# A change to a kernel

A Trainium2 kernel in raw Bass. Each change is traced through the code before it is run; then its result is given, and at the end why.

## The inputs

From the reference program:

~~~python
kernel_name = 'mk_conv_attn_hybrid_d2_conv_nhwc512_r4_12e8d4'
~~~

The reference program's inputs, by name, type and shape:

~~~text
x: float32 [8, 16, 16, 128]
L0_conv_Wf: float32 [128, 16]
L0_conv_bf: float32 [16]
L0_conv_Wg: float32 [128, 16]
L0_conv_bg: float32 [16]
L0_conv_Wh: float32 [128, 16]
L0_conv_bh: float32 [16]
L0_conv_Wv: float32 [16, 128]
L0_conv_bv: float32 [128]
L0_conv_gamma: float32 []
L1_attn_v: float32 [128, 1]
L1_attn_W1: float32 [128, 128]
L1_attn_W2: float32 [128, 128]
L1_attn_W3: float32 [128, 128]
L1_ffn_Wr: float32 [8, 128]
L1_ffn_br: float32 [8]
L1_ffn_W1: float32 [8, 128, 256]
L1_ffn_b1: float32 [8, 256]
L1_ffn_W2: float32 [8, 256, 128]
L1_ffn_b2: float32 [8, 128]
~~~

## The kernel

This version passes the check below. Parts that the changes do not touch are left out, as marked.

~~~python
from contextlib import ExitStack
import numpy as np
import concourse.bass as bass
from concourse import mybir
F32 = mybir.dt.float32
BF16 = mybir.dt.bfloat16
F16 = mybir.dt.float16
I32 = mybir.dt.int32
U32 = mybir.dt.uint32
ALU = mybir.AluOpType
ACT = mybir.ActivationFunctionType
AX_X = mybir.AxisListType.X
P = 128
B = 8
S = 256
D = 128
DH = 16
WIN = 5
OLD = WIN - 1
HALF = S // P
TS = 16
TILES = S // TS
E = 8
HID = 256
HH = HID // P
UNITS = E * HH
LEAD = 7
# ... lines 28 to 34 stand in the diff
WARM = 384
ALONE = 448
BURST = 512
NODES = 64
NODE_H = (np.log(22.0) - np.log(1e-8)) / (NODES - 1)
def node_constants():
    a = np.exp(np.log(1e-8) + NODE_H * np.arange(NODES)).astype(np.float32)
    h = np.float32(NODE_H)
    return a, h, float(np.sum(float(h) * np.tanh(a.astype(np.float64))))
def shape_constants():
    a, h, _ = node_constants()
    c = np.zeros((P, 2 * P + 1 + E + W4), np.float32)
    c[:, 0:P] = np.eye(P)
    c[0:NODES, P:2 * P] = h * np.float32(WS)
# ... lines 49 to 51 left out
    for j in range(OLD):
        c[:, 2 * P + 1 + E + j * B:2 * P + 1 + E + (j + 1) * B] = np.log(OLD - j) * WS
    return c
def build(nc, x, Wf, bf, Wg, bg, Wh, bh, Wv, bv, gamma, v, W1, W2, W3, Wr, br, F1, b1, F2, b2, consts, out):
# ... lines 56 to 58 left out
    with ExitStack() as ctx:
        def sb(name, shape, dt=F32):
            return ctx.enter_context(nc.sbuf_tensor(name, shape, dt))
        def pair(name, shape, dt=F32):
            return [sb(f"{name}{i}", shape, dt) for i in range(2)]
        def sem(name):
            return ctx.enter_context(nc.semaphore(name))
        bank = [ctx.enter_context(nc.psum_tensor(f"bank{i}", [P, 512], F32)) for i in range(8)]
        cst = sb("cst", [P, 2 * P + 1 + E + W4])
        ident = cst[:, 0:P]
# ... lines 69 to 79 left out
        def parts(name, n):
            return [sb(f"{name}_{i}", [P, n], F16) for i in range(2)]
        w2p, w3p, w13p, vp, nvp, wrp = (parts(n, P if n != "wrp" else E) for n in ("w2p", "w3p", "w13p", "vp", "nvp", "wrp"))
        f1p = parts("f1p", E * HID)
        wfg = sb("wfg", [P, 48])
        wh = sb("wh", [P, DH])
        bfg = sb("bfg", [48, 1])
        bhc = sb("bhc", [DH, 1])
        gam = sb("gam", [DH, 1])
        wv = sb("wv", [DH, P])
        bvc = sb("bvc", [P, 1])
# ... lines 91 to 93 left out
        f1 = sb("f1", [P, E, HID])
# ... lines 95 to 98 left out
        neghalf = sb("neghalf", [P, HALF])
        x_tok = sb("x_tok", [P, B * HALF, D])
        xT = sb("xT", [P, B, S])
        fT = sb("fT", [DH, B, S])
        gT = sb("gT", [DH, B, S])
        hh = sb("hh", [P, B * HALF, DH])
        nmax = pair("nmax", [P, HALF])
        esum = pair("esum", [P, HALF])
        rsum = pair("rsum", [P, HALF])
# ... lines 108 to 121 stand in the diff
        th = pair("th", [P, W5, 2])
        GF = pair("GF", [P, W4])
        Z = pair("Z", [NODES, W4])
        DE = pair("DE", [P, W5, 2])
        CC = pair("CC", [P, W5 + B, 2])
        C16 = pair("C16", [P, B, 2], F16)
        R2 = pair("R2", [P, B], F16)
        yh = sb("yh", [P, B])
        ybuf = pair("ybuf", [P, TS, B])
        t2T = sb("t2T", [P, B, TS])
# ... lines 132 to 137 left out
        xnT = [pair(f"xnT{i}_", [P, P], F16) for i in range(2)]
# ... lines 139 to 150 left out
        ones16 = sb("ones16", [P, BURST], F16)
# ... lines 152 to 160 left out
        psA = bank[0:2]
        psS = bank[2:4]
        psH = bank[4]
        psO = bank[5:7]
        psT = bank[7]
# ... lines 166 to 169 left out
        ones_set = sem("ones_set")
        pads, init = sem("pads"), sem("init")
        xt_ps, xt_sb, xt_sb_act, fg_ps, f_sb, g_sb, hh_ps, hh_sb = (
            sem(n) for n in ("xt_ps", "xt_sb", "xt_sb_act", "fg_ps", "f_sb", "g_sb", "hh_ps", "hh_sb"))
        wt_ps, wt_sb = sem("wt_ps"), sem("wt_sb")
        sc_ps, mx_done, exp_done, rs_done, pn_done = (sem(n) for n in ("sc_ps", "mx_done", "exp_done", "rs_done", "pn_done"))
        pt_ps, pt_sb, cx_ps, cx_sb, o_ps, t1_done = (sem(n) for n in ("pt_ps", "pt_sb", "cx_ps", "cx_sb", "o_ps", "t1_done"))
        tk_ps, bst_done, bmv_done, bve_done, brs_done, bnm_done = (
# ... lines 178 to 183 stand in the diff
        t1_ready = sem("t1_ready")
        tf_ready = sem("tf_ready")
        t2_ready = sem("t2_ready")
        score_ready = sem("score_ready")
        th_ready = sem("th_ready")
        th_rest_ready = sem("th_rest_ready")
# ... lines 190 to 195 left out
        y_ready = sem("y_ready")
# ... lines 197 to 215 left out
        def bc(ap, n=WIN):
            return ap.unsqueeze(1).to_broadcast([P, n, B])
        def in5(ap):
            return ap.rearrange("p (w b) -> p w b", b=B)
        def over_tiles(tile, tail):
            for k in range(TILES):
                tile(k, TS * k, TS, True)
            tail()
        PREV, LAST = TS * (TILES - 2), TS * (TILES - 1)
        LAST_PAR = (TILES - 1) % 2
        DONE = TS * TILES
# ... lines 227 to 229 left out
        tail_hidden = [psA[0], psA[1], psH]
# ... lines 231 to 233 left out
        def experts_step(k, base, i, last):
# ... lines 235 to 237 left out
            unit = expert = None
            if i >= LEAD and has:
                unit = (j % 2, jb, i - LEAD)
            if i < LEAD and has2:
                unit = (j2 % 2, jb2, i - LEAD + UNITS)
# ... lines 243 to 246 left out
            return ((j % 2, jb) if has else None), unit, expert
        @block.sync
        def _(sp):
# ... lines 250 to 259 left out
            sp.dma_start(f1[:, :, :], F1.rearrange("e d h -> d e h")).then_inc(ld_ffn, 16)
            sp.dma_start(f2[:, :, :], F2.rearrange("e (u p) d -> p (e u) d", p=P)).then_inc(ld_ffn, 16)
            def store(j, base):
                end = base + TS
                sp.wait_ge(acc_done, end)
                sp.wait_ge(b2_done, end)
                sp.dma_start(out_dram[:, base:base + TS, :], acc[j % 2][:, :]).then_inc(stored, 16)
            for j in range(TILES):
                store(j, j * TS)
# ... lines 269 to 282 stand in the diff
            pool.wait_ge(pads, 7)
            for b in range(B):
                pool.wait_ge(bve_done, b + 1)
                pool.tensor_tensor(brs[b % 2][:, :], bve[b % 2][:, :], neghalf[:, :], ALU.pow).then_inc(brs_done, 1)
            def tile(k, base, steps, chain):
                early, _, _ = experts_step(k, base, 0, k > TILES)
# ... lines 289 to 296 stand in the diff
                    pool.wait_ge(ve_done, jb + TS)
                    pool.tensor_tensor(mrs[:, :], mve[:, :], neghalf[:, 0:1], ALU.pow).then_inc(rstd_done, TS)
                    pool.wait_ge(rstd_done, jb + TS)
                    pool.wait_ge(copied, jb + TS)
                    pool.tensor_scalar(xn[:, :], acc[par][:, :], mmv[:, 0:1], mrs[:, 0:1], ALU.subtract, ALU.mult
                                       ).then_inc(xn_done, TS)
# ... lines 303 to 309 left out
                    pool.tensor_tensor(mask[:, :], mask0[:, :], mask1[:, :], ALU.add).then_inc(mask_done, TS)
                    pool.wait_ge(ul_done, jb + TS)
                    pool.tensor_scalar(u1[:, :], ul[:, :], 1.0, 1.0, ALU.mult, ALU.add).then_inc(u1_done, TS)
                    pool.wait_ge(u1_done, jb + TS)
                    pool.wait_ge(r2_done, jb + TS)
                    pool.tensor_tensor(el[:, :], u1[:, :], r2[:, :], ALU.mult).then_inc(el_done, TS)
                    pool.wait_ge(mask_done, jb + TS)
                    pool.wait_ge(el_done, jb + TS)
                    pool.tensor_tensor(rprob[:, :], el[:, :], mask[:, :], ALU.mult).then_inc(prob_done, TS)
                    pool.wait_ge(es_done, jb + TS)
                    pool.tensor_tensor(ers[:, :], es[:, :], negone[:, :], ALU.pow).then_inc(ers_done, TS)
# ... lines 321 to 326 stand in the diff
        @block.scalar
        def _(act):
            act.dma_start(wfg[:, 0:DH], Wf).then_inc(ld_attn, 16)
            act.dma_start(wfg[:, 32:32 + DH], Wg).then_inc(ld_attn, 16)
            act.dma_start(bfg[0:DH, :], bf.rearrange("(p o) -> p o", o=1)).then_inc(ld_attn, 16)
            act.dma_start(bfg[32:32 + DH, :], bg.rearrange("(p o) -> p o", o=1)).then_inc(ld_attn, 16)
            act.dma_start(wh[:, :], Wh).then_inc(ld_attn, 16)
            act.dma_start(wv[:, :], Wv).then_inc(ld_attn, 16)
            for g in (1, 3):
                act.wait_ge(xt_ps, g + 1)
                act.copy(xT[:, 2 * g:2 * g + 2, :].rearrange("p b s -> p (b s)"), bank[g][:, :]).then_inc(xt_sb_act, 1)
            def copy_g(c):
                act.wait_ge(ld_attn, 16 * 6)
# ... lines 340 to 348 stand in the diff
                    act.wait_ge(pt_ps, b - 1)
                for u in range(HALF):
                    act.activation(prob[b % 2][:, u, :], bank[b % 2][:, u * S:(u + 1) * S], ACT.Exp,
                                   bias=nmax[b % 2][:, u:u + 1], accum_out=esum[b % 2][:, u:u + 1]).then_inc(exp_done, 1)
            def copy_probT(b):
                act.wait_ge(pt_ps, b + 1)
                if b >= 2:
                    act.wait_ge(cx_ps, b - 1)
                act.copy(probT[b % 2][:, :, :].rearrange("p j n -> p (j n)"), bank[2 + b % 2][:, :]).then_inc(pt_sb, 1)
            def normalise(b):
                act.wait_ge(bnm_done, b + 1)
                act.wait_ge(brs_done, b + 1)
                if b >= 2:
                    act.wait_ge(ht_ps, b - 1)
                for u in range(HALF):
                    act.activation(hn[b % 2][:, u, :], bank[6][:, u * P:(u + 1) * P], ACT.Identity,
# ... lines 365 to 383 stand in the diff
                    copy_hT(i - 4)
                if 0 <= i - 3 < B:
                    normalise(i - 3)
            def tanh_of_item(p):
                act.activation(Tf[p][:, :], psA[p][:, 0:W5], ACT.Tanh, scale=1 / WS).then_inc(tf_ready, 1)
                act.activation(Tp[0][p][:, :], psA[p][:, 0:W5], ACT.Tanh, scale=1 / WS).then_inc(t1_ready, 1)
            def gelu_of_unit(jb, u):
# ... lines 391 to 396 stand in the diff
            act.activation(GF[1][0:NODES, :], Z[1][:, :], ACT.Tanh, bias=half_nodes, scale=half_nodes).then_inc(f_ready, 1)
            def tile(k, base, steps, chain):
                for i in range(steps):
                    first = k == 0 and i == 0
                    n = base + i
                    p = (i - 1) % 2
                    early, unit, _ = experts_step(k, base, i, k > TILES)
                    if chain and not first:
                        act.wait_ge(projected, n + 1)
                        tanh_of_item(p)
# ... lines 407 to 412 stand in the diff
                            act.wait_ge(dl_done, jb + TS)
                            act.activation(ul[:, :], dl[:, :], ACT.Tanh, scale=0.5).then_inc(ul_done, TS)
                    if chain and not first:
                        act.wait_ge(score_ready, n)
                        act.activation(th[p][:, 0:B, 1], psS[p][:, 0:B], ACT.Tanh, bias=-K0 / 2, scale=0.5 / WS
                                       ).then_inc(th_ready, 1)
                        act.activation(th[p][:, B:W4, 1], psS[p][:, B:W4], ACT.Tanh, bias=-K0 / 2, scale=0.5 / WS
                                       ).then_inc(th_rest_ready, 1)
                        act.activation(GF[p][:, 0:W4 - B], psS[p][:, B:W4], ACT.Relu, bias=K0 * WS, scale=-1.0
# ... lines 422 to 424 left out
                    if early and i == 1:
# ... lines 426 to 428 left out
                        act.copy(acc[par][:, :], psT[:, 0:P]).then_inc(copied, TS)
                    if early and i == 3:
                        act.wait_ge(xn_ps, jb + TS)
                        act.copy(xnT[0][par][:, :], psT[:, 0:P]).then_inc(xnT_done, TS)
                    if early and i == 8:
                        act.wait_ge(ul_done, jb + TS)
                        act.activation(rl[:, :], ul[:, :], ACT.Identity, bias=1.0, scale=-1.0).then_inc(rl_done, TS)
                    if chain and not first:
                        act.wait_ge(z_ready, n + 1)
                        act.wait_ge(g_ready, n + 1)
                        act.activation(GF[p][0:NODES, :], Z[p][:, :], ACT.Tanh, bias=half_nodes, scale=half_nodes).then_inc(f_ready, 1)
            def tail():
                def gelu(t):
                    jb, u = tail_units[t]
                    act.wait_ge(up_ps, jb + u + 1)
                    act.activation(hidt[t % 3][:, :], tail_hidden[t % 3][:, 0:P], ACT.Gelu, bias=b1T[:, u:u + 1], scale=1 / WS
# ... lines 445 to 450 left out
                act.copy(acc[LAST_PAR][:, :], psT[:, 0:P]).then_inc(copied, TS)
# ... lines 452 to 454 left out
                act.copy(xnT[0][LAST_PAR][:, :], psT[:, 0:P]).then_inc(xnT_done, TS)
                for t in range(FRESH, len(tail_units)):
                    gelu(t)
                    if t == FRESH + 1:
                        act.wait_ge(dl_done, DONE)
                        act.activation(ul[:, :], dl[:, :], ACT.Tanh, scale=0.5).then_inc(ul_done, TS)
                        act.wait_ge(ul_done, DONE)
                        act.activation(rl[:, :], ul[:, :], ACT.Identity, bias=1.0, scale=-1.0).then_inc(rl_done, TS)
# ... lines 463 to 471 stand in the diff
            def project_fg(c):
                pe.wait_ge((xt_sb, xt_sb_act)[c % 2], c // 2 + 1)
                if c == 0:
                    pe.wait_ge(ld_attn, 16 * 6)
                    pe.wait_ge(prep, 1)
# ... lines 477 to 491 stand in the diff
            def scores(b):
                pe.wait_ge(f_sb, b // 2 + 1)
                pe.wait_ge(g_sb, b // 2 + 1)
                if b < 2:
# ... lines 496 to 501 stand in the diff
                mm.then_inc(sc_ps, 1)
            def transpose_prob(b):
# ... lines 504 to 509 stand in the diff
                                          prob[b % 2][:, u, j * P:(j + 1) * P], ident)
# ... lines 511 to 519 stand in the diff
                mm.then_inc(cx_ps, 1)
            def project_out(b):
                pe.wait_ge(cx_sb, b + 1)
# ... lines 523 to 556 stand in the diff
                    context(i - 2)
                if i == B + 3:
# ... lines 559 to 568 stand in the diff
            pe.wait_ge(pads, 3)
            pe.wait_ge(h1_done, B)
            pe.wait_ge(h2_done, B)
            pe.wait_ge(exp_done, 2 * B)
            pe.wait_ge(split, SPLITS)
            pe.wait_ge(vws, 1)
            PRODUCTS = [(0, 0), (0, 1), (1, 0)]
            ALL_PRODUCTS = PRODUCTS + [(1, 1)]
            FIRST_PART, SECOND_PART = [(0, 0), (1, 0)], [(0, 1), (1, 1)]
            def product(out, weight, data, start, stop, which=PRODUCTS):
                for n, (i, j) in enumerate(which):
                    mm = pe.matmul(out, weight[i], data[j], start=(start and n == 0),
                                   stop=(stop and n == len(which) - 1))
                return mm
            w2w, w3w, w13w, nvw = ([t[:, :] for t in w] for w in (w2p, w3p, w13p, nvp))
# ... lines 584 to 590 stand in the diff
                    pe.transpose(psT[:, 0:P], t2T[:, :, :].rearrange("p b t -> p (b t)"), ident).then_inc(tok_ps, TS)
                if i == 2:
                    pe.wait_ge(xn_done, jb + TS)
                    pe.transpose(psT[:, 0:P], xn[:, :], ident).then_inc(xn_ps, TS)
                if i == 5:
                    pe.wait_ge(xnT_done, jb + TS)
                    pe.wait_ge(xnT2_done, jb + TS)
                    for n, (i3, j2) in enumerate(PRODUCTS):
                        mm = pe.matmul(psT[:, 0:E], xnT[j2][par][:, :], wrp[i3][:, :], start=(n == 0),
                                       stop=(n == len(PRODUCTS) - 1))
                    mm.then_inc(lg_ps, TS)
                if i == 11:
                    pe.wait_ge(comb_done, jb + TS)
                    pe.transpose(psT[:, 0:P], comb[par][:, :], ident).then_inc(ct_ps, TS)
                if i == 13:
# ... lines 606 to 611 stand in the diff
                    p = (i - 1) % 2
                    early, unit, _ = experts_step(k, base, i, k > TILES)
                    q = i % 2
                    if chain and not first:
                        relu = [bc(C16[p][:, :, 1]), bc(R2[p][:, :])]
                        pe.wait_ge(r1_ready, n)
                        product(in5(psA[p][:, 0:W5]), w3w, relu, False, False, FIRST_PART)
                        pe.wait_ge(t2_ready, n)
                        product(psS[p][:, 0:W4], nvw, [Tp[j][1 - p][:, B:W5] for j in range(2)], True, False)
                        pe.wait_ge(r2_ready, n)
                        product(in5(psA[p][:, 0:W5]), w3w, relu, False, True, SECOND_PART).then_inc(projected, 1)
                    if chain and n < S - 1:
# ... lines 624 to 629 stand in the diff
                            pe.wait_ge(g_ready, 1)
# ... lines 631 to 644 stand in the diff
                        pe.wait_ge(gelu_done, before[1] + before[2] + 1)
                    if unit:
                        jp, jb, u = unit
                        if not before:
                            if k == 1 and u == 0:
                                pe.wait_ge(f1_lo, UNITS)
                            else:
                                pe.wait_ge(gelu_done, jb + u)
                        product(psH[:, 0:P], [f1p[m][:, u * P:(u + 1) * P] for m in range(2)],
                                [xnT[m][jp][:, :] for m in range(2)], True, True, ALL_PRODUCTS).then_inc(up_ps, 1)
                    if before:
                        jp, jb, u = before
                        e, half = u // HH, u % HH
                        pe.wait_ge(gelu_done, jb + u + 1)
                        if half == 0 and not (k == 1 and e < 2):
                            pe.wait_ge(acc_done, jb + 2 * (e - 2) + 2)
                        mm = pe.matmul(psO[e % 2][:, 0:D], hid[u % 2][:, :], f2[:, u, :],
# ... lines 662 to 668 stand in the diff
                    jb, u = tail_units[t]
                    pe.wait_ge(gelu_done, jb + u - 2)
                    product(tail_hidden[t % 3][:, 0:P], [f1p[m][:, u * P:(u + 1) * P] for m in range(2)],
                            [xnT[m][(jb // TS) % 2][:, :] for m in range(2)], True, True, ALL_PRODUCTS).then_inc(up_ps, 1)
                def down_from(data, jb, u):
                    e, half = u // HH, u % HH
                    pe.wait_ge(gelu_done, jb + u + 1)
                    if half == 0:
                        if jb == LAST and 2 <= e < 4:
                            pe.wait_ge(th_rest_ready, S - 1)
                            pe.wait_ge(g_ready, S)
                        else:
                            pe.wait_ge(acc_done, jb + 2 * (e - (4 if jb == LAST and e >= 4 else 2)) + 2)
                    mm = pe.matmul(out_bank(jb, e)[:, 0:D], data[:, :], f2[:, u, :], start=(half == 0), stop=(half == HH - 1))
                    if half == HH - 1:
                        mm.then_inc(down_ps, 2)
# ... lines 685 to 689 left out
                early_work(0, LAST_PAR, LAST)
# ... lines 691 to 693 left out
                early_work(2, LAST_PAR, LAST)
                down(FRESH - 2)
                down(FRESH - 1)
                early_work(5, LAST_PAR, LAST)
                n = len(tail_units)
                for t in range(FRESH, n + 2):
# ... lines 700 to 703 left out
                    if t == FRESH + 11:
                        early_work(11, LAST_PAR, LAST)
                    if t == FRESH + 13:
                        early_work(13, LAST_PAR, LAST)
            over_tiles(tile, tail)
        @block.vector
        def _(dve):
            def split2(whole, to, done):
                dve.tensor_scalar(to[0][:, :], whole, WS, None, ALU.mult).then_inc(split, 1)
# ... lines 713 to 718 stand in the diff
                dve.wait_ge(xt_ps, g + 1)
                dve.tensor_copy(xT[:, 2 * g:2 * g + 2, :].rearrange("p b s -> p (b s)"), bank[g][:, :]).then_inc(xt_sb, 1)
            dve.wait_ge(ld_w, 16 * 4)
            dve.tensor_scalar(vrep_ws[:, :], vcol[:, 0:1].to_broadcast([P, P]), WS, None, ALU.mult).then_inc(vws, 1)
            dve.tensor_copy(vrep[:, :], vcol[:, 0:1].to_broadcast([P, P])).then_inc(prep, 1)
            dve.tensor_tensor(w13[:, :], w1[:, :], w3[:, :], ALU.add).then_inc(prep, 1)
            def copy_f(c):
                dve.wait_ge(ld_attn, 16 * 6)
                dve.wait_ge(fg_ps, c + 1)
                dve.tensor_scalar(fT[:, 2 * c:2 * c + 2, :].rearrange("p b s -> p (b s)"), bank[6 + c % 2][0:DH, :],
                                  bfg[0:DH, 0:1], None, ALU.add).then_inc(f_sb, 1)
            copy_f(0)
            def split_weights():
                dve.wait_ge(prep, 3)
                done = 0
                for whole, to in ((w2, w2p), (w3, w3p), (w13, w13p), (vrep, vp)):
                    done = split2(whole[:, :], to, done)
                dve.wait_ge(split, done)
                for i in range(2):
                    dve.tensor_scalar(nvp[i][:, :], vp[i][:, :], -1.0, None, ALU.mult).then_inc(split, 1)
                return done + 2
            def row_max(b):
# ... lines 741 to 743 left out
                dve.tensor_reduce(nmax[b % 2][:, :], bank[b % 2][:, :].rearrange("p (u m) -> p u m", u=HALF),
                                  AX_X, ALU.max, negate=True).then_inc(mx_done, 1)
            def normalise_prob(b):
# ... lines 747 to 749 left out
                for u in range(HALF):
                    ins = dve.tensor_scalar(prob[b % 2][:, u, :], prob[b % 2][:, u, :], rsum[b % 2][:, u:u + 1], None,
                                            ALU.mult)
                ins.then_inc(pn_done, 1)
            def context(b):
                dve.wait_ge(ld_bias, 16 * 3)
                dve.wait_ge(cx_ps, b + 1)
                if b >= 2:
                    dve.wait_ge(o_ps, b - 1)
                dve.tensor_scalar(ctxT[b % 2][:, :], bank[4][0:DH, 0:S], bhc[:, 0:1], gam[:, 0:1], ALU.add, ALU.mult
# ... lines 760 to 766 stand in the diff
                for u in range(HALF):
                    dve.bn_stats(bst[b % 2][:, u, :], bank[6][:, u * P:(u + 1) * P]).then_inc(bst_done, 1)
                dve.wait_ge(bst_done, 2 * (b + 1))
                if b >= 2:
                    dve.wait_ge(bnm_done, b - 1)
                for u in range(HALF):
# ... lines 773 to 776 left out
                    dve.wait_ge(brs_done, b - 1)
                dve.tensor_scalar(bve[b % 2][:, :], bmv[b % 2][:, :, 1], EPS, None, ALU.add).then_inc(bve_done, 1)
            def shift(b):
                dve.wait_ge(brs_done, b + 1)
                if b >= 2:
                    dve.wait_ge(hn_done, 2 * (b - 1))
# ... lines 783 to 792 stand in the diff
                    dve.memset(th[q][:, W4:W5, 1], 1.0).then_inc(init, 1)
                    dve.memset(CC[q][:, :, :], 0.0).then_inc(init, 1)
                    dve.memset(GF[q][NODES:P, :], 0.0).then_inc(init, 1)
                    dve.memset(Z[q][:, :], 1.0).then_inc(z_ready if q == 1 else init, 1)
                dve.memset(C16[0][:, :, :], 0.0).then_inc(r1_ready, 1)
                dve.memset(R2[0][:, :], 0.0).then_inc(r2_ready, 1)
            for i in range(B + 4):
# ... lines 800 to 806 left out
                    context(i - 2)
                if i < B:
                    normalise_prob(i)
                if 0 <= i - 3 < B:
                    shift(i - 3)
                if 0 <= i - 2 < B:
# ... lines 813 to 836 stand in the diff
                if i == 7:
                    dve.wait_ge(top_done, n)
                    dve.tensor_scalar(dl[:, :], lg[:, :], top[:, 0:1], None, ALU.subtract).then_inc(dl_done, TS)
                if i == 9:
                    dve.wait_ge(rl_done, n)
                    dve.reciprocal(r2[:, :], rl[:, :]).then_inc(r2_done, TS)
# ... lines 843 to 845 left out
            def early_behind(i, par, jb):
# ... lines 847 to 852 left out
                if i == 4:
                    dve.wait_ge(xnT_done, n)
                    dve.tensor_tensor(xnT[1][par][:, :], psT[:, 0:P], xnT[0][par][:, :], ALU.subtract
                                      ).then_inc(xnT2_done, TS)
                if i == 6:
                    dve.wait_ge(lg_ps, n)
                    dve.scalar_tensor_tensor(lg[:, :], psT[:, 0:E], 1 / WS, brb[:, :], ALU.mult, ALU.add
# ... lines 860 to 868 left out
                if i == B2_STEP:
                    dve.wait_ge(b2_ps, n)
                    dve.wait_ge(acc_done, jb + (10 if jb == LAST else 2 * ((i - ACC_LAG + 1) // 2)))
                    dve.tensor_tensor(acc[par][:, :], acc[par][:, :], psT[:, 0:P], ALU.add).then_inc(b2_done, TS)
            def mix(p, a, b, out=None):
                flat = [t[:, a:b, :].rearrange("p c two -> p (c two)") for t in (out or CC[p], th[p], DE[p])]
                return dve.tensor_tensor_scan(flat[0], flat[1], flat[2], 0.0, ALU.mult, ALU.add)
            def halves(to, frm, side, by):
                return dve.scalar_tensor_tensor(DE[to][:, :, side].rearrange("p (w b) -> p w b", b=B),
                                                CC[frm][:, B:W5 + B, 1].rearrange("p (w b) -> p w b", b=B), by,
                                                bc(yh[:, :]), ALU.mult, ALU.add)
            def add_expert(par, jb, e):
# ... lines 881 to 884 left out
                else:
                    dve.wait_ge(acc_done, jb + 2 * e)
                if e == (5 if jb == LAST else (B2_STEP + 1 - ACC_LAG) // 2):
                    dve.wait_ge(b2_done, jb + TS)
                dve.scalar_tensor_tensor(acc[par][:, :], out_bank(jb, e)[:, 0:D], comb[par][:, e:e + 1], acc[par][:, :],
                                         ALU.mult, ALU.add).then_inc(acc_done, 2)
# ... lines 891 to 897 stand in the diff
            def tile(k, base, steps, chain):
                for i in range(steps):
                    n = base + i
                    p, q = (i - 1) % 2, i % 2
                    early, _, expert = experts_step(k, base, i, k > TILES)
                    here = chain and not (k == 0 and i == 0)
                    if here:
                        dve.wait_ge(t1_ready, n + 1)
                        dve.tensor_tensor(Tp[1][p][:, :], Tf[p][:, :], Tp[0][p][:, :], ALU.subtract
# ... lines 907 to 912 left out
                    if early:
                        early_in_front(i, *early)
                    if here:
                        dve.wait_ge(th_ready, n)
                        dve.wait_ge(d_ready, n)
                        dve.wait_ge(e_ready, n)
                        mix(p, 0, B, C16[q]).then_inc(r1_ready, 1)
                        mix(p, 0, B).then_inc(crit_ready, 1)
                        attended = CC[p][:, 0:B, 1]
                        dve.wait_ge(crit_ready, n)
# ... lines 923 to 929 stand in the diff
                        dve.wait_ge(th_rest_ready, n)
                        mix(p, B, W5).then_inc(c_ready, 1)
                        dve.wait_ge(y_ready, n + 1)
                        dve.tensor_scalar(yh[:, :], y, 0.5, None, ALU.mult).then_inc(yh_ready, 1)
                    if early:
                        early_behind(i, *early)
# ... lines 936 to 982 left out
~~~

## The check

Each version is built for the chip and then run in the instruction-level simulator with its race detector on. The run must end, and the outputs must be finite and agree with the reference within bounds. A version can fail by a data race, a semaphore race, a deadlock, NaN or inf, wrong values, a read of memory that it has not written, or a refusal by the build. The simulator fills memory that was never written with NaN and refuses most reads of bytes that still belong to an earlier tile.

## Change 1, to the kernel above

~~~diff
--- before.py
+++ after.py
@@ -28,7 +28,7 @@
 ACC_LAG = 11
 W5 = WIN * B
 W4 = OLD * B
-HCOLS = (S + WIN) * B
+HEAD = 2 * TS
 B2_STEP = 14
 EPS = 1e-5
 WS = 64.0
@@ -108,14 +108,14 @@
         prob = pair("prob", [P, HALF, S])
         probT = pair("probT", [P, HALF, S])
         ctxT = pair("ctxT", [DH, S])
-        t1T = sb("t1T", [P, S, B])
+        t1T = sb("t1T", [P, B, S])
         bst = pair("bst", [P, HALF, 6])
         bmv = pair("bmv", [P, HALF, 2])
         bve = pair("bve", [P, HALF])
         brs = pair("brs", [P, HALF])
         bnm = pair("bnm", [P, HALF])
         hn = pair("hn", [P, HALF, D])
-        hT = sb("hT", [P, S + WIN, B])
+        hT = sb("hT", [P, B, S + WIN])
         hp = [sb(f"hp{i}", [P, S + WIN, B], F16) for i in range(2)]
         Tf = pair("Tf", [P, W5])
         Tp = [pair(f"Tp{i}_", [P, W5], F16) for i in range(2)]
@@ -178,6 +178,7 @@
             sem(n) for n in ("tk_ps", "bst_done", "bmv_done", "bve_done", "brs_done", "bnm_done"))
         hn_done, ht_ps, ht_done = sem("hn_done"), sem("ht_ps"), sem("ht_done")
         h1_done, h2_done = sem("h1_done"), sem("h2_done")
+        by_time = sem("by_time")
         split, f1_hi, f1_lo = sem("split"), sem("f1_hi"), sem("f1_lo")
         projected = sem("projected")
         vws = sem("vws")
@@ -269,14 +270,14 @@
             sp.wait_ge(stored, (TILES + 1) * TS)
         @block.gpsimd
         def _(pool):
-            for t in [hT] + hp:
+            pool.memset(hT[:, :, S:S + WIN], 0.0).then_inc(pads, 1)
+            for t in hp:
                 pool.memset(t[:, S:S + WIN, :], 0.0).then_inc(pads, 1)
             pool.memset(neghalf[:, :], -0.5).then_inc(pads, 1)
             pool.memset(negone[:, :], -1.0).then_inc(pads, 1)
             pool.dma_start(bhc[:, :], bh.rearrange("(p o) -> p o", o=1)).then_inc(ld_bias, 16)
             pool.dma_start(bvc[:, :], bv.rearrange("(p o) -> p o", o=1)).then_inc(ld_bias, 16)
             pool.dma_start(gam[:, :], gamma.partition_broadcast(DH)).then_inc(ld_bias, 16)
-            pool.memset(ones16[:, :], 1.0).then_inc(ones_set, 1)
             pool.memset(acc[1][:, :], 0.0).then_inc(stored, TS)
             for t in comb:
                 pool.memset(t[:, :], 0.0).then_inc(pads, 1)
@@ -289,8 +290,7 @@
                 if early:
                     par, jb = early
                     pool.wait_ge(y_ready, jb + TS)
-                    t1 = t1T[:, :, :].rearrange("p t b -> p (t b)")[:, jb * B:(jb + TS) * B]
-                    pool.tensor_tensor(t2T[:, :, :].rearrange("p b t -> p t b"), in5(t1), ybuf[par][:, :, :], ALU.add
+                    pool.tensor_tensor(t2T[:, :, :], t1T[:, :, jb:jb + TS], ybuf[par][:, :, :].rearrange("p t b -> p b t"), ALU.add
                                        ).then_inc(t2_done, TS)
                     pool.wait_ge(aggr, jb + TS)
                     pool.tensor_scalar(mve[:, :], mmv[:, 1:2], 1.0, EPS, ALU.mult, ALU.add).then_inc(ve_done, TS)
@@ -321,6 +321,14 @@
                     pool.wait_ge(ers_done, jb + TS)
                     pool.wait_ge(prob_done, jb + TS)
                     pool.tensor_scalar(comb[par][:, 0:E], rprob[:, :], ers[:, 0:1], None, ALU.mult).then_inc(comb_done, TS)
+                if k + 2 < TILES:
+                    t = (k + 2) * TS
+                    rows = hT[:, :, t:t + TS].rearrange("p b t -> p t b")
+                    if k == 0:
+                        pool.wait_ge(ht_done, B)
+                    pool.tensor_tensor(hp[0][:, t:t + TS, :], rows, rows, ALU.max).then_inc(by_time, 1)
+                    pool.wait_ge(by_time, 2 * k + 1)
+                    pool.tensor_tensor(hp[1][:, t:t + TS, :], rows, hp[0][:, t:t + TS, :], ALU.subtract).then_inc(by_time, 1)
             def tail():
                 tile(TILES, DONE, TS, False)
             over_tiles(tile, tail)
@@ -340,9 +348,11 @@
                 act.wait_ge(fg_ps, c + 1)
                 act.activation(gT[:, 2 * c:2 * c + 2, :].rearrange("p b s -> p (b s)"), bank[6 + c % 2][32:32 + DH, :],
                                ACT.Identity, bias=bfg[32:32 + DH, 0:1]).then_inc(g_sb, 1)
-            def copy_hh():
-                act.wait_ge(hh_ps, 1)
-                act.copy(hh[:, :, :].rearrange("p i d -> p (i d)"), bank[4][:, 0:B * HALF * DH]).then_inc(hh_sb, 1)
+            def copy_hh(c):
+                part = 2 * HALF * DH
+                act.wait_ge(hh_ps, c + 1)
+                act.copy(hh[:, :, :].rearrange("p i d -> p (i d)")[:, c * part:(c + 1) * part],
+                         bank[4][:, S + c * part:S + (c + 1) * part]).then_inc(hh_sb, 1)
             def exp_rows(b):
                 act.wait_ge(mx_done, b + 1)
                 if b >= 2:
@@ -365,19 +375,19 @@
                                    bias=bnm[b % 2][:, u:u + 1], scale=brs[b % 2][:, u:u + 1]).then_inc(hn_done, 1)
             def copy_hT(b):
                 act.wait_ge(ht_ps, b + 1)
-                act.copy(hp[0][:, 0:S, b], bank[7][:, 0:S]).then_inc(h1_done, 1)
-                act.copy(hT[:, 0:S, b], bank[7][:, 0:S]).then_inc(ht_done, 1)
+                act.copy(hT[:, b, 0:S], bank[7][:, 0:S]).then_inc(ht_done, 1)
+                act.copy(hp[0][:, 0:HEAD, b], bank[7][:, 0:HEAD]).then_inc(h1_done, 1)
             copy_g(0)
             for i in range(B + 4):
                 if i < 3:
                     copy_g(i + 1)
+                if i < 4:
+                    copy_hh(i)
                 if i < B:
                     exp_rows(i)
                 if i == B:
                     act.wait_ge(prep, 2)
                     act.activation(ul[:, :], vrep[:, 0:E], ACT.Gelu)
-                if i == 1:
-                    copy_hh()
                 if 0 <= i - 1 < B:
                     copy_probT(i - 1)
                 if 0 <= i - 4 < B:
@@ -391,6 +401,8 @@
                 act.wait_ge(up_ps, jb + u + 1)
                 act.activation(hid[u % 2][:, :], psH[:, 0:P], ACT.Gelu, bias=b1T[:, u:u + 1], scale=1 / WS
                                ).then_inc(gelu_done, 1)
+            f1_cols = f1[:, :, :].rearrange("p e h -> p (e h)")
+            act.wait_ge(wt_ps, 1)
             act.wait_ge(projected, 1)
             tanh_of_item(1)
             act.wait_ge(z_ready, 1)
@@ -407,6 +419,9 @@
                     before = experts_step(k, base, i - 1, False)[1] if i else experts_step(k - 1, base - TS, TS - 1, False)[1]
                     if before:
                         gelu_of_unit(*before[1:])
+                    if k == 0:
+                        at = slice(i * P, (i + 1) * P)
+                        act.activation(f1p[0][:, at], f1_cols[:, at], ACT.Identity, scale=WS).then_inc(f1_hi, 1)
                     if early:
                         par, jb = early
                         if i == 8:
@@ -463,9 +478,17 @@
             over_tiles(tile, tail)
         @block.tensor
         def _(pe):
+            def idle_products(to, n, cols=BURST // 2):
+                for _ in range(n):
+                    pe.matmul(to[:, 0:cols], ones16[:, 0:P], ones16[:, 0:cols], start=True, stop=True)
+            FULL = 4
+            extra = [2]
+            pe.wait_ge(ones_set, 1)
+            idle_products(bank[4], 10, BURST)
             pe.wait_ge(ld_cst, 16)
             for g in range(4):
                 pe.wait_ge(ld_x[g], 16)
+                idle_products(bank[g], 2)
                 for c in range(4):
                     mm = pe.transpose(bank[g][:, c * P:(c + 1) * P], x_tok[:, 4 * g + c, :], ident)
                 mm.then_inc(xt_ps, 1)
@@ -477,15 +500,18 @@
                 if c >= 2:
                     pe.wait_ge(f_sb, c - 1)
                     pe.wait_ge(g_sb, c - 1)
+                idle_products(bank[6 + c % 2], 2)
                 pe.matmul(bank[6 + c % 2][0:48, :], wfg[:, :], xT[:, 2 * c:2 * c + 2, :].rearrange("p b s -> p (b s)"),
                           start=True, stop=True).then_inc(fg_ps, 1)
-            def project_h():
-                pe.wait_ge(xt_sb, 2)
-                pe.wait_ge(xt_sb_act, 2)
-                for t in range(B * HALF):
-                    mm = pe.matmul(bank[4][:, t * DH:(t + 1) * DH],
+            def project_h(c):
+                if c == 3:
+                    pe.wait_ge(cx_sb, 1)
+                pe.wait_ge((xt_sb, xt_sb_act)[c % 2], c // 2 + 1)
+                for t in range(2 * HALF * c, 2 * HALF * (c + 1)):
+                    mm = pe.matmul(bank[4][:, S + t * DH:S + (t + 1) * DH],
                                    xT[:, t // HALF, (t % HALF) * P:(t % HALF + 1) * P], wh[:, :], start=True, stop=True)
                 mm.then_inc(hh_ps, 1)
+            def transpose_weights():
                 pe.wait_ge(ld_ffn, 16 * 6)
                 pe.transpose(bank[5][:, 0:E], wr_rows[:, :], ident[0:E, 0:E])
                 pe.transpose(bank[5][:, 64:64 + UNITS], b1_rows[:, :], ident[0:UNITS, 0:UNITS]).then_inc(wt_ps, 1)
@@ -496,6 +522,7 @@
                     pe.wait_ge((xt_sb, xt_sb_act)[b], 1)
                 if b >= 2:
                     pe.wait_ge(exp_done, 2 * (b - 1))
+                idle_products(bank[b % 2], extra[0])
                 for u in range(HALF):
                     mm = pe.matmul(bank[b % 2][:, u * S:(u + 1) * S], fT[:, b, u * P:(u + 1) * P], gT[:, b, :],
                                    start=True, stop=True)
@@ -504,6 +531,7 @@
                 pe.wait_ge(pn_done, b + 1)
                 if b >= 2:
                     pe.wait_ge(pt_sb, b - 1)
+                idle_products(bank[2 + b % 2], extra[0])
                 for j in range(HALF):
                     for u in range(HALF):
                         mm = pe.transpose(bank[2 + b % 2][:, j * S + u * P:j * S + (u + 1) * P],
@@ -511,9 +539,10 @@
                 mm.then_inc(pt_ps, 1)
             def context(b):
                 pe.wait_ge(pt_sb, b + 1)
-                pe.wait_ge(hh_sb, 1)
+                pe.wait_ge(hh_sb, min(b + 3, 4))
                 if b >= 1:
                     pe.wait_ge(cx_sb, b)
+                idle_products(bank[4], extra[0])
                 for j in range(HALF):
                     mm = pe.matmul(bank[4][0:DH, 0:S], hh[:, HALF * b + j, :], probT[b % 2][:, j, :],
                                    start=(j == 0), stop=(j == HALF - 1))
@@ -523,34 +552,38 @@
                 pe.wait_ge(wt_sb, 1)
                 if b >= 1:
                     pe.wait_ge(t1_done, b)
+                idle_products(bank[5], extra[0])
                 pe.matmul(bank[5][:, 0:S], wv[:, :], ctxT[b % 2][:, :], start=True, stop=True).then_inc(o_ps, 1)
             def transpose_t1(b):
                 pe.wait_ge(t1_done, b + 1)
                 if b >= 1:
                     pe.wait_ge(hn_done, 2 * b)
                     pe.wait_ge(bst_done, 2 * b)
+                idle_products(bank[6], extra[0])
                 for u in range(HALF):
-                    mm = pe.transpose(bank[6][:, u * P:(u + 1) * P], t1T[:, u * P:(u + 1) * P, b], ident)
+                    mm = pe.transpose(bank[6][:, u * P:(u + 1) * P], t1T[:, b, u * P:(u + 1) * P], ident)
                 mm.then_inc(tk_ps, 1)
             def transpose_h(b):
                 pe.wait_ge(hn_done, 2 * (b + 1))
                 if b >= 1:
                     pe.wait_ge(ht_done, b)
-                    pe.wait_ge(h2_done, b)
+                    pe.wait_ge(h1_done, b)
+                idle_products(bank[7], extra[0])
                 for u in range(HALF):
                     mm = pe.transpose(bank[7][:, u * P:(u + 1) * P], hn[b % 2][:, u, :], ident)
                 mm.then_inc(ht_ps, 1)
             def idle_burst():
                 pe.wait_ge(pt_sb, B)
-                pe.wait_ge(ones_set, 1)
-                for _ in range(6):
-                    pe.matmul(bank[2][:, 0:BURST], ones16[:, 0:P], ones16[:, :], start=True, stop=True)
+                idle_products(bank[2], 6, BURST)
             project_fg(0)
             for i in range(B + 4):
+                extra[0] = 0 if FULL <= i < B else 2
                 if i < 3:
                     project_fg(i + 1)
                 if i < B:
                     scores(i)
+                if i < 4:
+                    project_h(i)
                 if 0 <= i - 3 < B:
                     transpose_t1(i - 3)
                 if 0 <= i - 2 < B:
@@ -559,10 +592,10 @@
                     idle_burst()
                 if 0 <= i - 4 < B:
                     transpose_h(i - 4)
-                if i == 0:
-                    project_h()
                 if 0 <= i - 1 < B:
                     transpose_prob(i - 1)
+                if i == 1:
+                    transpose_weights()
                 if 0 <= i - 2 < B:
                     project_out(i - 2)
             idle_burst()
@@ -584,7 +617,7 @@
             def h_parts(k, i, steps):
                 return [hp[j][:, k * TS + i:k * TS + i + steps, :].rearrange("p t b -> p (t b)") for j in range(2)]
             product(psA[1][:, 0:W5], w2w, h_parts(0, 0, WIN), True, True).then_inc(projected, 1)
-            warm_in = hp[0][:, 0:ALONE // B, :].rearrange("p t b -> p (t b)")
+            warm_in = ones16[:, 0:ALONE]
             def early_work(i, par, jb):
                 if i == 0:
                     pe.wait_ge(t2_done, jb + TS)
@@ -606,6 +639,8 @@
                     pe.wait_ge(ct_done, jb + TS)
                     pe.matmul(psT[:, 0:P], combT[:, :], b2s[:, :], start=True, stop=True).then_inc(b2_ps, TS)
             def tile(k, base, steps, chain):
+                if 1 <= k < TILES - 1:
+                    pe.wait_ge(by_time, 2 * k)
                 for i in range(steps):
                     first = k == 0 and i == 0
                     n = base + i
@@ -624,6 +659,8 @@
                         if first:
                             pe.wait_ge(t1_ready, 1)
                         product(psA[q][:, 0:W5], w2w, h_parts(k, i + 1, WIN), True, False)
+                        product(in5(psA[q][:, 0:W5]), w13w, [bc(h) for h in h_parts(k, i, 1)],
+                                False, False)
                     if chain and not first:
                         pe.wait_ge(f_ready, n)
                         if n == 1:
@@ -631,14 +668,14 @@
                         pe.matmul(psS[p][:, 0:W4], fold_w, GF[1 - p][:, :], start=False, stop=False)
                         pe.wait_ge(tf_ready, n + 1)
                         pe.matmul(psS[p][:, 0:W4], vrep_ws[:, :], Tf[p][:, 0:W4], start=False, stop=True).then_inc(score_ready, 1)
-                    if chain and n < S - 1:
-                        product(in5(psA[q][:, 0:W5]), w13w, [bc(h) for h in h_parts(k, i, 1)],
-                                False, False)
                     if chain and not first:
                         pe.wait_ge(t1_ready, n + 1)
-                        for _ in range(1 if unit else 3):
-                            cols = WARM if unit else ALONE
-                            pe.matmul(psA[p][:, 64:64 + cols], w2w[0], warm_in[:, 0:cols], start=True, stop=True)
+                        if early and i == B2_STEP - 1:
+                            early_work(i, *early)
+                        else:
+                            for _ in range(1 if unit else 3):
+                                cols = WARM if unit else ALONE
+                                pe.matmul(psA[p][:, 64:64 + cols], w2w[0], warm_in[:, 0:cols], start=True, stop=True)
                     _, before, _ = (experts_step(k, base, i - 1, k > TILES) if i else
                                     experts_step(k - 1, base - TS, TS - 1, k - 1 > TILES))
                     if before:
@@ -662,7 +699,7 @@
                                        start=(half == 0), stop=(half == HH - 1))
                         if half == HH - 1:
                             mm.then_inc(down_ps, 2)
-                    if early:
+                    if early and not (chain and i == B2_STEP - 1):
                         early_work(i, *early)
             def tail():
                 def up(t):
@@ -713,6 +750,7 @@
                 dve.wait_ge(split, done + 1)
                 dve.scalar_tensor_tensor(to[1][:, :], whole, WS, to[0][:, :], ALU.mult, ALU.subtract).then_inc(split, 1)
                 return done + 2
+            dve.memset(ones16[:, :], 1.0).then_inc(ones_set, 1)
             dve.memset(b2s[:, :], 0.0).then_inc(b2_zero, 1)
             dve.memset(wfg[:, DH:32], 0.0).then_inc(prep, 1)
             for g in (0, 2):
@@ -760,7 +798,7 @@
                                   ).then_inc(cx_sb, 1)
             def residual(b):
                 dve.wait_ge(o_ps, b + 1)
-                dve.scalar_tensor_tensor(t1T[:, :, b], bank[5][:, 0:S], bvc[:, 0:1], xT[:, b, :], ALU.add, ALU.add
+                dve.scalar_tensor_tensor(t1T[:, b, :], bank[5][:, 0:S], bvc[:, 0:1], xT[:, b, :], ALU.add, ALU.add
                                          ).then_inc(t1_done, 1)
             def moments(b):
                 dve.wait_ge(tk_ps, b + 1)
@@ -783,10 +821,10 @@
                 dve.scalar_tensor_tensor(bnm[b % 2][:, :], bmv[b % 2][:, :, 0], -1.0, brs[b % 2][:, :], ALU.mult,
                                          ALU.mult).then_inc(bnm_done, 1)
             def second_part_h(b):
-                dve.wait_ge(ht_ps, b + 1)
                 dve.wait_ge(h1_done, b + 1)
                 dve.wait_ge(ht_done, b + 1)
-                dve.tensor_tensor(hp[1][:, 0:S, b], bank[7][:, 0:S], hp[0][:, 0:S, b], ALU.subtract).then_inc(h2_done, 1)
+                dve.tensor_tensor(hp[1][:, 0:HEAD, b], hT[:, b, 0:HEAD], hp[0][:, 0:HEAD, b], ALU.subtract
+                                  ).then_inc(h2_done, 1)
             def initial_state():
                 for q in range(2):
                     dve.memset(th[q][:, :, 0], 0.0).then_inc(init, 1)
@@ -813,24 +851,24 @@
                     residual(i - 2)
                 if 0 <= i - 4 < B:
                     second_part_h(i - 4)
-                if i == 0:
-                    done = split_weights()
                 if i == 1:
                     dve.wait_ge(wt_ps, 1)
                     dve.tensor_copy(wrT[:, :], bank[5][:, 0:E]).then_inc(prep, 1)
                     dve.tensor_copy(b1T[:, :], bank[5][:, 64:64 + UNITS]).then_inc(wt_sb, 1)
+                if i == B:
+                    initial_state()
+                if i == B + 1:
+                    done = split_weights()
                     dve.wait_ge(prep, 4)
                     split2(wrT[:, :], wrp, done)
-                if i == B:
-                    initial_state()
             dve.wait_ge(init, 9)
             dve.tensor_copy(GF[1][NODES:P, :], g_init[NODES:P, :]).then_inc(g_ready, 1)
             dve.wait_ge(t1_ready, 1)
             dve.tensor_tensor(Tp[1][1][:, :], Tf[1][:, :], Tp[0][1][:, :], ALU.subtract).then_inc(t2_ready, 1)
             dve.wait_ge(ht_done, B)
-            dve.tensor_copy(ybuf[0][:, 0, :], hT[:, 0, :]).then_inc(y_ready, 1)
+            dve.tensor_copy(ybuf[0][:, 0, :], hT[:, :, 0]).then_inc(y_ready, 1)
             for side, ready in ((0, d_ready), (1, e_ready)):
-                dve.tensor_scalar(DE[0][:, :, side].rearrange("p (w b) -> p w b", b=B), bc(hT[:, 0, :]), 0.5, None,
+                dve.tensor_scalar(DE[0][:, :, side].rearrange("p (w b) -> p w b", b=B), bc(hT[:, :, 0]), 0.5, None,
                                   ALU.mult).then_inc(ready, 1)
             def early_in_front(i, par, jb):
                 n = jb + TS
@@ -891,7 +929,6 @@
             f1_cols = f1[:, :, :].rearrange("p e h -> p (e h)")
             def split_f1(u):
                 at = slice(u * P, (u + 1) * P)
-                dve.tensor_scalar(f1p[0][:, at], f1_cols[:, at], WS, None, ALU.mult).then_inc(f1_hi, 1)
                 dve.wait_ge(f1_hi, u + 1)
                 dve.scalar_tensor_tensor(f1p[1][:, at], f1_cols[:, at], WS, f1p[0][:, at], ALU.mult, ALU.subtract
                                          ).then_inc(f1_lo, 1)
@@ -923,7 +960,7 @@
                         dve.wait_ge(r1_ready, n + 1)
                         dve.scalar_tensor_tensor(R2[q][:, :], attended, 0.0, C16[q][:, :, 1], ALU.max, ALU.subtract
                                                  ).then_inc(r2_ready, 1)
-                        h = hT[:, n, :]
+                        h = hT[:, :, n]
                         y = ybuf[k % 2][:, i, :]
                         dve.scalar_tensor_tensor(y, attended, 0.0, h, ALU.max, ALU.add
                                                  ).then_inc(y_ready, 1)
~~~

### Trace

1. Diff in order.
   - HEAD = 32 replaces HCOLS.
   - t1T and hT become [P, B, time].
   - New semaphore by_time. Pool pads are re-split, and the ones16 memset moves to Vector.
   - Pool builds hp chunks for times 32 and up.
   - copy_hh is split in four, reading bank 4 columns 256..511. copy_hT writes hp[0] only for times 0..31.
   - Scalar takes over f1p[0].
   - Tensor gains idle_products in banks 0..7, and project_h is split over i = 0..3. transpose_weights moves to i = 1.
   - warm_in becomes ones16. The w13w product and early_work(13) move earlier.
   - Vector: split_weights moves to i = B+1, second_part_h shrinks, and the hT reads are re-indexed.

2. pads: hT one, hp two, neghalf, negone, comb two: 7, which matches `pool.wait_ge(pads, 7)`. Tensor's `pads, 3` still covers hT and both hp pads, the first three on Pool's FIFO queue. ones16 is written by Vector's first memset, and Tensor waits `ones_set, 1` before its first use.

3. Does PE read hp rows that Pool has not written? Tile k uses `h_parts(k, i + 1, WIN)`, so its last time is 16k+20, inside chunk k+1. Pool's tile k-1 writes chunk (k-1)+2 = k+1 and brings by_time to 2k. PE waits `by_time, 2 * k`.
   - k=0 needs times up to 20, under HEAD = 32, covered by h1_done and h2_done at B.
   - k=1 needs chunk 2, so by_time 2.
   - k=14 needs chunk 15, so by_time 28.
   - k=15 needs chunk 15, already waited for, and the pads 256..260.

   The counts agree.

4. Does by_time close a cycle? Pool's tile k-1 raises it after its router work, which needs Tensor steps of tile k-1 only. PE waits at the head of tile k. Pool's hT read waits `ht_done, B` at k=0, and hp[1] waits 2k+1 for hp[0]. No cycle appears.

5. hT and bank 7: in second_part_h Vector no longer reads bank 7. transpose_h(b) waits ht_done b and h1_done b, both raised by the remaining reader of its output, Scalar. second_part_h reads hT and hp[0] after both counts. The reads `hT[:, :, n]` come after `ht_done, B`. The new index order matches the shape everywhere printed, t2T's operands ([P, B, 16] each) included.

6. Scalar's f1p[0]: 16 steps at k=0 give 16 slices of 128, and Vector waits `f1_hi, u + 1` before the residual. f1 is loaded because `wt_ps, 1` follows PE's `ld_ffn, 16 * 6`. How many loads ld_ffn counts is partly in left-out lines.

7. Idle products overwrite banks, so each needs its old readers finished.
   - bank[6 + c%2] comes after the f_sb and g_sb waits for c-2.
   - bank[b%2] comes after exp_done.
   - Banks 2 and 3 at transpose_prob(0) and (1) need the xT copies of groups 2 and 3. project_fg(2) waited xt_sb 2 at i=1 and project_fg(3) waited xt_sb_act 2 at i=2, both earlier on PE.
   - Bank 5 comes after wt_sb and t1_done, and bank 6 after hn_done and bst_done.

   All closed.

8. In the loop over i, bank 4 carries three things: context in columns 0..255, hh in 256..511, and their readers. Is every PE write to it ordered against every other engine's read of it? Per the Trainium skill's PSUM page, a Tensor write and a Scalar read in one bank and quadrant collide even at disjoint columns. In the loop over i, the writers on PE are project_h(0..3) and context, its idle products included. Readers there are copy_hh(c) on Scalar and context(b) on Vector.

9. PE context(0) at i=2 waits hh_sb 3, and context(1) waits 4. project_h(3) waits `cx_sb, 1`, so it follows Vector's read of context(0). It also follows context(0)'s hh_sb 3 on PE, so copy_hh(0..2) are done. Those are closed.

10. project_h(1): its own waits are `(xt_sb, xt_sb_act)[1] >= 1`. The PE waits after project_h(0) are project_fg(2)'s (xt_sb 2, f_sb 1, g_sb 1) and scores(1)'s (f_sb 1, g_sb 1, xt_sb_act 1). Scalar's order is copy_g(0) (g_sb 1), copy_g(1), copy_hh(0), exp_rows(0). g_sb 1 precedes copy_hh(0), so nothing makes PE wait for hh_sb 1. project_h(1) writes bank 4 columns 320..383 while copy_hh(0) may read 256..319, on all 128 partitions.

11. project_h(2): scores(2) waits `exp_done, 2`, which is exp_rows(0). Scalar follows that with copy_g(2), copy_hh(1), exp_rows(1). project_fg(3) waits only xt_sb_act 2, f_sb 2 and g_sb 2, and g_sb 2 is copy_g(1). The next wait on hh_sb is in context(0), which comes after project_h(2). So copy_hh(1) and project_h(2) are unordered too. The old project_h wrote everything and signalled once, and context waited `hh_sb, 1` before touching the bank.

12. Does a start flag also spoil hh? A start clears bits, not data, and each hh slice is a single start-and-stop product. The values survive, and context's two-product group is not interleaved with another start. So the finding is ordering alone.

13. Can the split stall? Scalar i=3 waits hh_ps 4. PE's project_h(3) waits cx_sb 1 from Vector's context(0), which needs PE context(0) at i=2 with hh_sb 3 and pt_sb 1, both from earlier Scalar trips. It advances. Vector's i=1 wait for wt_ps needs PE's transpose_prob(0), whose pn_done 1 came from Vector at i=0. It advances.

14. w13w now follows w2w directly in psA[q], before any other start there. warm_in writes psA[p] columns 64 and up after t1_ready n+1, and its ones are finite. early_work(13) still follows its ct_done wait. split_weights completes before PE's `split, SPLITS`.

15. Weighing: data, counts and progress hold. The open place is bank 4, where project_h(1) against copy_hh(0) and project_h(2) against copy_hh(1) have no wait between Tensor write and Scalar read of one bank. Their columns are disjoint, so the fault rests on the check treating the bank as the unit. The forecast is a PSUM bank conflict, with a pass possible if only overlapping bytes, or only accesses that actually meet in time, count.

Verdict before the run: it fails with a data race (chance of passing: 39 in 100).

### Result

The version was refused by the build.

~~~text
AssertionError: tensor_tensor on nc.gpsimd: max with in0 dt.float32, in1 dt.float32 and out dt.float16 has no Pool-engine datapath: with a floating-point out the Pool engine runs only pow, or add, subtract and mult on floating-point inputs (neuron-cc: NCC_IBIR766 "the Pool engine only supports pow/add/subtract/mult for float TensorTensor", or NCC_IXCG966 / NCC_IXCG083 when in0 is a 32- or 64-bit integer); use nc.vector.tensor_tensor
  line 271, in build: @block.gpsimd
  line 334, in _: over_tiles(tile, tail)
  line 223, in over_tiles: tile(k, TS * k, TS, True)
  line 329, in tile: pool.tensor_tensor(hp[0][:, t:t + TS, :], rows, rows, ALU.max).then_inc(by_time, 1)
~~~

## Trying a fix

The message refuses the Pool call `pool.tensor_tensor(hp[0][:, t:t + TS, :], rows, rows, ALU.max)`: both inputs are float32 `hT`, the output is float16 `hp[0]`, and Pool has no `tensor_tensor` max with a floating-point output. Change 1 added that line, as a copy and cast written as the maximum of `rows` with itself, and it is reached at k = 0 because `k + 2 < TILES` holds. A repair has to round the same values to float16 on Pool and still raise `by_time` once before its wait for 2k + 1. A multiply by 1.0 does so; Pool already runs `tensor_scalar` with `ALU.mult` for `comb`. Moving the call to Vector would undo the placement the change wanted. The other printed Pool `tensor_tensor` calls use pow, add, subtract or mult, so none repeats the slip.

~~~diff
--- before.py
+++ after.py
@@ -327,5 +327,5 @@
                     if k == 0:
                         pool.wait_ge(ht_done, B)
-                    pool.tensor_tensor(hp[0][:, t:t + TS, :], rows, rows, ALU.max).then_inc(by_time, 1)
+                    pool.tensor_scalar(hp[0][:, t:t + TS, :], rows, 1.0, None, ALU.mult).then_inc(by_time, 1)
                     pool.wait_ge(by_time, 2 * k + 1)
                     pool.tensor_tensor(hp[1][:, t:t + TS, :], rows, hp[0][:, t:t + TS, :], ALU.subtract).then_inc(by_time, 1)
~~~

Multiplying by 1.0 changes no value before the float16 rounding, and the counts on `by_time` stay as they were, so the refusal should go. The refusal may have hidden the open place of steps 10 and 11, where `project_h(1)` and `project_h(2)` write bank 4 with no wait for `copy_hh(0)` and `copy_hh(1)`. Their columns are disjoint, so a pass rests on the check not joining them by bank. That risk roughly balances the clean remainder. Chance of passing: 54 in 100.

The patched version failed with a data race.

~~~text
PsumBankConflict: PSUM bank conflict (core 0): Activation READ(bank4) and the earlier PE WRITE(bank4) both use PSUM bank 4, partitions 0-31, and nothing orders them: the earlier instruction is PE instruction #59 and engine Activation is only synchronized with PE instructions through #48. Two engines may not access one 2048-byte PSUM bank within the same 32-partition quadrant at the same time, reads included and whether or not their bytes overlap (here partitions 0-127 on PE and 0-127 on Activation): the bank is one single-ported RAM per partition and the hardware does not arbitrate. On trn2 the NEFF runs to completion and NRT reports TRAINIUM_NC_ERROR_TYPE_PSUM_COLLISION (NRT_EXEC_COMPLETED_WITH_ERR, code 1004), a colliding read can return corrupted data and a colliding Activation or DVE write is mostly dropped; measured for every pairing of a PE write, an Activation read or write and a DVE read or write in one block, clean across quadrants and across banks. Order the two with a semaphore wait, or put them on different banks. (neuron-cc's scheduler fences such pairs, in a pass concou
~~~

### A second try, on top of the first

The refusal is gone, and the bank 4 fault that it hid now shows, as steps 10 and 11 foresaw. Counting PE matmuls and transposes from the start: 10 idle, 24 for the four x groups, 3 each for `project_fg(0)` and `project_fg(1)`, 4 for `scores(0)`, 4 for `project_h(0)`, which ends at #48. `project_fg(2)`, `scores(1)` and `project_h(1)` add 3, 4 and 4, ending at #59. So Activation's read is `copy_hh(0)`, synchronized through `hh_ps` 1, against `project_h(1)`. `project_h(2)` against `copy_hh(1)` is the same slip. The split of `project_h` set both off. PE must wait for `hh_sb` c before `project_h(c)`; one line there closes both pairs and keeps the split. The message is cut after its remark on neuron-cc.

~~~diff
--- before.py
+++ after.py
@@ -505,4 +505,6 @@
                           start=True, stop=True).then_inc(fg_ps, 1)
             def project_h(c):
+                if c >= 1:
+                    pe.wait_ge(hh_sb, c)
                 if c == 3:
                     pe.wait_ge(cx_sb, 1)
~~~

Each later write of hh now follows the Scalar copy of the part before it. No cycle appears: `copy_hh(0)` needs only `project_h(0)`, and `copy_hh(1)` needs `project_h(1)` and Scalar work fed by earlier products. `context(0)` still waits for 3, and `project_h(3)` for `cx_sb` 1, so Vector's reads stay apart too. The other bank waits of step 7 hold on a recount. What remains is a fault in later tiles or left-out lines that this one hid. Chance of passing: 77 in 100.

The patched version passed the check.

The run confirms the two patches together, not on a chip; the run of the first patch showed the multiply accepted by the build. The waits cure the bank 4 fault and give up the overlap of `copy_hh(0)` and `copy_hh(1)` with the next `project_h`. At c = 3 the added wait orders nothing new, since `context(0)` has already waited for 3. Waits before those two calls in the loop over i would serve as well.

## Why change 1 failed

The rule that decides the refusal comes from the builder: an operation that one engine runs may have no datapath on another, and the output's dtype counts as well. Before the change Scalar filled hp[0] with `act.copy`, so Pool never made this cast.

The hidden fault falls under the rule of step 8: disjoint columns do not separate two engines in one bank and quadrant. One signal for the whole of hh had kept every write of hh ahead of Scalar's read.

The trace in hindsight. Step 3 went wrong by omission. It treated the Pool chunk writes only as a question of counts and never quoted the `ALU.max` line, so the operation's legality on Pool was assumed. Step 4 looked only for a cycle. Every Pool tensor_tensor printed in the earlier kernel uses pow, add or mult, so max and subtract were the new tensor_tensor operations there and called for a check; of the two, subtract was accepted. Step 3 also names one pad too many for k = 15: the last `w2w` product has n = 254 and reads times 255 to 259, not 260. Nothing turned on it.

The bank 4 finding of steps 10 and 11 was right as a second fault. Once the refusal was gone, the run reported the first of the pairs named, and the patched version, which orders both, passed. The second pair was never reported by itself. Step 15 left open whether the check takes the bank as its unit; the run shows that it does, within a quadrant. A build refusal comes before any race, though, so the verdict of a data race ranked the wrong place first.

To carry over. When a change gives Pool a new tensor_tensor, check its operation and dtypes against what that engine runs before tracing its semaphores: with a floating-point output the builder accepts only pow, or add, subtract and mult on floating-point inputs. When a change splits one product group into parts with their own signals, order each later write to the same bank and quadrant after the other engine's read of the part before it, or put the parts in different banks.
